# A change to a kernel

A Trainium2 kernel in raw Bass. Each change is traced through the code before it is run; then its result is given, and at the end why.

## The inputs

The reference program's inputs, by name, type and shape:

~~~text
x: float32 [4, 1024, 256]
ctx_1024: float32 [4, 77, 256]
_lenS2: int32 [4]
L0_attn_ln_w: float32 [256]
L0_attn_ln_b: float32 [256]
L0_attn_Wq: float32 [256, 256]
L0_attn_Wk: float32 [256, 256]
L0_attn_Wv: float32 [256, 512]
L0_attn_conv_q: float32 [256, 4]
L0_attn_conv_k: float32 [256, 4]
L0_attn_conv_v: float32 [512, 4]
L0_attn_Wb: float32 [256, 4]
L0_attn_Wa: float32 [256, 4]
L0_attn_A_log: float32 [4]
L0_attn_dt_bias: float32 [4]
L0_attn_Wg: float32 [256, 512]
L0_attn_norm_w: float32 [128]
L0_attn_Wo: float32 [512, 256]
L0_xattn_Wq: float32 [256, 1024]
L0_xattn_Wk: float32 [256, 1024]
L0_xattn_Wv: float32 [256, 1024]
L0_xattn_Wo: float32 [1024, 256]
L0_xattn_q_norm_w: float32 [64]
L0_xattn_k_norm_w: float32 [64]
L0_ffn_router_w: float32 [8, 256]
L0_ffn_gate_w: float32 [8, 256, 512]
L0_ffn_gate_b: float32 [8, 512]
L0_ffn_up_w: float32 [8, 256, 512]
L0_ffn_up_b: float32 [8, 512]
L0_ffn_down_w: float32 [8, 512, 256]
L0_ffn_down_b: float32 [8, 256]
~~~

## The kernel

This version passes the check below. Parts that the changes do not touch are left out, as marked.

~~~python
from contextlib import ExitStack, contextmanager
import numpy as np
import concourse.bass as bass
from concourse import mybir
P = 128
F32 = mybir.dt.float32
I32 = mybir.dt.int32
ALU = mybir.AluOpType
ACT = mybir.ActivationFunctionType
AX_X = mybir.AxisListType.X
BATCH, SEQ, D = 4, 1024, 256
KD = D // P
TILES = BATCH * SEQ // P
BLK = 4
BT = BLK * P
BLOCKS = TILES // BLK
H, HK, HV, TAPS = 4, 64, 128, 4
DK, DV = H * HK, H * HV
QKV = 2 * DK + DV
CHUNKS = SEQ // P
EPS = 1e-5
NORM_EPS = 1e-6
G_BETA, G_CUM, G_END, G_NEG, G_ALL = 0, H, 2 * H, 3 * H, 4 * H
GATES = 4 * H + 2
# ... lines 25 to 31 stand in the diff
FT = (TILES * P * 2) // P + NE - 1
REGION = TILES + 1
C_ID, C_LE, C_GT, C_GE, C_ONE = 0, P, 2 * P, 3 * P, 4 * P
HP = P // 2
C_LEV = 5 * P
# ... lines 37 to 46 left out
def constants():
# ... lines 48 to 56 left out
        at = C_LEV + n * HP // 2
        c[:, at:at + HP // 2] = (r // (2 * s) == k[:, :HP // 2] // s) & (r % (2 * s) >= s)
    one, other = np.arange(256) // 16, np.arange(256) % 16
# ... lines 60 to 80 left out
def project_stage(nc, a, s):
    with ExitStack() as ctx:
        sb = lambda n, shape: ctx.enter_context(nc.sbuf_tensor(n, shape, F32))
        bank = lambda n: ctx.enter_context(nc.psum_tensor(n, [P, 512], F32))
# ... lines 85 to 148 left out
        ss_done = sem("ss_done")
# ... lines 150 to 173 left out
        def _(sp):
            sp.dma_start(xin[0][:], x_v[0]).then_inc(x_in[0], 16)
            sp.dma_start(con[:], a["consts"]).then_inc(weights_in, 16)
            for k, w in enumerate((a["L0_attn_Wq"], a["L0_attn_Wk"], a["L0_attn_Wv"])):
                lo = (0, DK, 2 * DK)[k]
# ... lines 179 to 184 left out
            for k, w in enumerate((a["L0_attn_conv_q"], a["L0_attn_conv_k"], a["L0_attn_conv_v"])):
                lo, n = (0, DK // P, 2 * DK // P)[k], w.shape[0] // P
# ... lines 187 to 191 left out
            for k, w in enumerate((a["L0_attn_A_log"], a["L0_attn_dt_bias"])):
                sp.dma_start(head_row[:, k, :],
                             w.rearrange("(a h) -> a h", a=1).broadcast_to([P, H])).then_inc(weights_in, 16)
# ... lines 195 to 218 left out
        def _(pool):
# ... lines 220 to 222 left out
            with pool.Fori(0, BLOCKS // 2) as i:
                for b in range(2):
                    n = i * 2 + b
                    for k in range(2):
                        pool.wait_ge(tok_taken[0], n * (NCT // 2) + k + 1)
                        pool.wait_ge(tok_taken[1], n * (NCT // 2) + k + 1)
                        pool.wait_ge(ss_done, n)
# ... lines 230 to 307 left out
        def _(act):
# ... lines 309 to 315 left out
            def x_out(n, b):
                act.wait_ge(xT_done, n + 1)
                for c in range(KD):
                    nc.scalar.activation(xnT[b][:, c, :], ps_x[c][:], ACT.Identity,
                                         bias=ln_wb[:, 1, c:c + 1],
                                         scale=ln_wb[:, 0, c:c + 1]).then_inc(xnT_done, 1)
# ... lines 322 to 324 left out
            with act.Fori(0, BLOCKS // 2) as i:
                for b in range(2):
# ... lines 327 to 334 left out
                    def take_tokens(m):
# ... lines 336 to 338 left out
                        nc.scalar.activation(tok[b][:, :, m * P:(m + 1) * P],
                                             ps_t[m % 2][:].rearrange("p (t c) -> p t c", t=BLK),
                                             ACT.Copy).then_inc(tok_taken[m % 2], 1)
                    for j in range(NCT + 4):
                        if j < NCT:
# ... lines 344 to 346 left out
                            nc.scalar.activation(conv_y[j % 4][:], ps_j[j % 2][:], ACT.Copy,
                                                 scale=taps[:, j, TAPS - 1:TAPS]).then_inc(proj_taken[j % 2], 1)
# ... lines 349 to 359 left out
                        if j == NCT + 1:
                            block_sd(n + 2)
                            act.wait_ge(ss_done, n + 1)
# ... lines 363 to 366 left out
            nc.scalar.activation(sm[:, 2], sm[:, 1], ACT.Exp, scale=-1.0).then_inc(exps_done, 1)
# ... lines 368 to 372 left out
            sums = ps_ba[:, 0:3 * P].rearrange("p (k t h) -> p k t h", k=3, h=H)
            nc.scalar.activation(sm[:, 5], sums[:, 0], ACT.Exp).then_inc(cum_exp, 1)
            nc.scalar.activation(gb[:, :, G_CUM:G_CUM + H], sums[:, 0], ACT.Exp).then_inc(sums_exp, 1)
            nc.scalar.activation(sm[:, 1], sums[:, 1], ACT.Exp).then_inc(sums_exp, 1)
            for r in range(2):
                half = slice(r * HK, (r + 1) * HK)
# ... lines 379 to 382 left out
            nc.scalar.activation(aT[:], ps_g[:, 0:P], ACT.Copy).then_inc(step_sb, 1)
            act.wait_ge(step_sb, 1)
            nc.scalar.activation(aT[:, 0:1], aT[:, 0:1], ACT.Copy, scale=0.0).then_inc(aT_done, 1)
            act.wait_ge(cum_turned, 1)
            nc.scalar.activation(cT[:], ps_g[:, P:2 * P], ACT.Copy).then_inc(cT_done, 1)
        @block.vector
        def _(dve):
# ... lines 390 to 402 left out
            def normalise(n, b):
                dve.wait_ge(sd_done, n + 1)
                nc.vector.reciprocal(rstd[:], rstd[:]).then_inc(rstd_done, 1)
# ... lines 406 to 410 left out
            def logits_out(n):
# ... lines 412 to 414 left out
                nc.vector.tensor_copy(kept, logit if isinstance(n, int) else logit.unsqueeze(1)).then_inc(ba_sb, 1)
            def gates_out():
# ... lines 417 to 429 left out
                nc.vector.reciprocal(gb[:, :, G_BETA:G_BETA + H], sm[:, 0]).then_inc(beta_done, 1)
# ... lines 431 to 452 left out
            with dve.Fori(0, BLOCKS // 2) as i:
                for b in range(2):
# ... lines 455 to 470 left out
                    nc.vector.tensor_reduce(ss[:], sq[:].rearrange("p t (h d) -> p t h d", d=HK), AX_X,
                                            ALU.add).then_inc(ss_done, 1)
                    dve.wait_ge(norm_sd, n + 1)
                    nc.vector.reciprocal(rn[:], rn[:]).then_inc(norm_r, 1)
# ... lines 475 to 480 left out
def delta_stage(nc, a, s):
    with ExitStack() as ctx:
        sb = lambda n, shape: ctx.enter_context(nc.sbuf_tensor(n, shape, F32))
        sem = ctx.enter_context(stage_semaphores(nc))
        G, R, HALF = range(BATCH), range(2), range(2)
        per = lambda n, shape: [sb(f"{n}{b}", shape) for b in G]
# ... lines 487 to 498 left out
        NB, LANE = P // B0, B0 * B0
# ... lines 500 to 520 left out
        S = per("S", [P, 2, HV])
# ... lines 522 to 551 left out
        half = lambda k: slice(HP * k, HP * k + HP)
        at = lambda c, b: c * BATCH + b + 1
        LEVS, SLOTS = (4, 5), 16
# ... lines 555 to 564 left out
        def run(new, ready, tail, after=None, rest=None):
# ... lines 566 to 581 left out
        def _(sp):
# ... lines 583 to 602 left out
            def diagonals_out(c, par):
                sp.wait_ge(pk_done, at(c, BATCH - 1))
# ... lines 605 to 611 left out
            def inverses_out(c):
# ... lines 613 to 618 left out
                for k, t, out in ((1, XT16, t_out), (0, X16, u_out)):
                    for n in range(NB):
                        part, lo = slice(n * B0, (n + 1) * B0), n % (NB // 2) * B0
                        sp.dma_start(image[k, part, :, lo:lo + B0].rearrange("r u c -> u r c"),
                                     t[part, 0:LANE].rearrange("u (r c) -> u r c", r=B0)).then_inc(out, 16)
            def inverses_in(c):
                if c:
                    sp.wait_ge(z6_done, at(c - 1, BATCH - 1))
                sp.wait_ge(t_out, (c + 1) * NB * 16)
                sp.dma_start(T_all[:], image[1]).then_inc(t_in, 16)
                if c:
                    sp.wait_ge(y6_done, at(c - 1, BATCH - 1))
# ... lines 631 to 665 left out
        def _(pool):
            nc.gpsimd.memset(eps[:], EPS).then_inc(set_up, 1)
            for t in (U_all, T_all):
                nc.gpsimd.memset(t[:], 0.0).then_inc(set_up, 1)
            for b in G:
                nc.gpsimd.memset(S[b][:], 0.0).then_inc(set_up, 1)
                for k in R:
                    nc.gpsimd.memset(UF[k][b][:], 0.0).then_inc(set_up, 1)
            def diagonal(c, b):
                pool.wait_ge(qk_in[b], c * 80 + 80)
                if c:
                    pool.wait_ge(pq_done, at(c, b) - BATCH)
                nc.gpsimd.tensor_tensor(
# ... lines 679 to 681 left out
                    ident.unsqueeze(1).unsqueeze(1).broadcast_to([P, 2, 2, P]), ALU.mult).then_inc(diag_done, 1)
            def decayed(c, b, par):
# ... lines 684 to 686 left out
                nc.gpsimd.tensor_tensor(qkgT[par][b][:].rearrange("p (w t) j -> p w t j", w=2),
                                        qkT[b][:].rearrange("p (w t) j -> p w t j", w=2),
                                        grow[b][:].unsqueeze(1).broadcast_to([P, 2, 2, P]), ALU.mult).then_inc(qkg_done, 1)
# ... lines 690 to 719 left out
        def _(pe):
            pe.wait_ge(weights_in, 32)
            pe.wait_ge(set_up, 3 + 3 * BATCH)
            def products(c, w, free, crossed, done):
                def round_of(pair, k):
                    for t in range(2):
                        for b, r in ((pair[0], k), (pair[1], 1 - k)):
                            rows = half(r)
# ... lines 728 to 752 left out
            def ready(f, c, par):
# ... lines 754 to 789 left out
                if f in X_AT:
                    lev, some = X_AT[f]
                    for b in some:
                        pe.wait_ge(y_sb, lat(c, lev, b))
                        for k in range(H):
                            for r in HALF:
                                lo = 4 * HP + k * HP if lev < LEVS[-1] else k * P + r * HP
# ... lines 797 to 877 left out
        def _(act):
            act.wait_ge(weights_in, 32)
            act.wait_ge(set_up, 3 + 3 * BATCH)
            def new(f, c, par):
                if f in (1, 2):
                    for b in (FIRST, SECOND)[f - 1]:
# ... lines 884 to 886 left out
                        nc.scalar.activation(flat(qkT[b]), M[b][:], ACT.Copy).then_inc(qkT_sb, 1)
            def ready(f, c, par):
                if f in X_AT:
                    lev, some = X_AT[f]
                    for b in some:
                        act.wait_ge(x_done, lat(c, lev, b))
                        if lev < LEVS[-1]:
                            nc.scalar.activation(flat(U[b]), M[b][:, 4 * HP:8 * HP], ACT.Copy).then_inc(x_sb, 1)
# ... lines 895 to 900 left out
                if f in Y6_AT:
                    for b in Y6_AT[f]:
                        act.wait_ge(y6_done, at(c, b))
                        nc.scalar.activation(UF[par][b][0:HP, :, HP:P],
                                             M[b][0:HP, 0:4 * HP].rearrange("p (k j) -> p k j", k=H), ACT.Copy,
                                             scale=-1.0).then_inc(u12_sb, 1)
            def updates_out(c, b):
                act.wait_ge(u_done, at(c, b))
                nc.scalar.activation(flat(u[b]), A[b % 2], ACT.Copy).then_inc(u_sb, 1)
# ... lines 910 to 920 left out
            def gated_out(c, b):
                act.wait_ge(ogT_done, at(c, b))
                nc.scalar.activation(flat(ogT[b]), A[b % 2], ACT.Copy, scale=norm_w[:, 0:1]).then_inc(ogT_sb, 1)
# ... lines 924 to 926 left out
            def normed(c, b):
                act.wait_ge(sh_done, at(c, b))
                nc.scalar.activation(x1t[b][:], x1t[b][:], ACT.Identity, bias=shift[b][:, 0:1],
                                     scale=rstd[b][:, 0:1]).then_inc(x1_done, 1)
# ... lines 931 to 943 left out
        def _(dve):
# ... lines 945 to 970 left out
            def each(v, m, left, right):
                shape = [P, m, m, m]
                for q in range(B0 // (2 * m)):
                    last = nc.vector.tensor_tensor(
# ... lines 975 to 1050 left out
            def gated(c, b):
                dve.wait_ge(rs_sd, at(c, b))
                nc.vector.reciprocal(ssum[b][:], ssum[b][:]).then_inc(rs_done, 1)
# ... lines 1054 to 1072 left out
            def norm_terms(c, b):
                dve.wait_ge(sd_done, at(c, b))
                nc.vector.reciprocal(rstd[b][:], rstd[b][:]).then_inc(r_done, 1)
# ... lines 1076 to 1083 left out
                if f == 7:
                    residual(c, b)
                if f == 9:
                    norm_terms(c, b)
            def after(f, c, par, b):
# ... lines 1089 to 1094 stand in the diff
        bank = lambda n: ctx.enter_context(nc.psum_tensor(n, [P, 512], F32))
        sem = ctx.enter_context(stage_semaphores(nc))
        XJ = XW // P
        G = range(BATCH)
        per = lambda n, shape: [sb(f"{n}{b}", shape) for b in G]
        con = s["con"]
        w_k = sb("xw_k", [P, KD, XW])
        w_v = sb("xw_v", [P, KD, XW])
        w_o = sb("xw_o", [P, XJ, D])
        nw = sb("xnw", [P, 2])
        eps = sb("eps3", [P, 1])
        cx = sb("cx", [P, BATCH, D])
        cxT = sb("cxT", [P, KD, BATCH, CTX])
        k_sb = per("k_sb", [P, XW])
        k_sq = sb("k_sq", [P, XW])
# ... lines 1110 to 1116 stand in the diff
        madd = sb("madd3", [P, BATCH, CTX])
        blank = sb("blank3", [P, NE * REGION, ENT])
        ps_c = [bank(f"ps_c{h}") for h in range(2)]
        ps_k = [bank(f"ps_k{h}") for h in range(2)]
        ps_v = [bank(f"ps_v{h}") for h in range(2)]
        ps_kT = [bank(f"ps_kT{h}") for h in range(2)]
        (ctx_in, weights_in, wv_in, set_up, nw_done, cxT_done, cxT_sb, k_done, vT_done, k_out, sq_done, ss_done,
         sd_done, r_done, rm_done, len_done, valid_done, m_half, madd_done, k_scaled, kT_done, kT_sb, vT_sb,
         vw_done, vw_low, vw_high, stored, blank_set) = [
            sem(f"c_{n}") for n in
            ("ctx_in weights_in wv_in set_up nw_done cxT_done cxT_sb k_done vT_done k_out sq_done ss_done sd_done "
# ... lines 1128 to 1130 left out
        PAIRS = XJ // 2
# ... lines 1132 to 1134 left out
        def _(sp):
            sp.dma_start(cx[0:CTX], a["ctx_1024"].rearrange("b p d -> p b d")).then_inc(ctx_in, 16)
            sp.dma_start(w_k[:], a["L0_xattn_Wk"].rearrange("(k p) n -> p k n", p=P)).then_inc(weights_in, 16)
            sp.dma_start(ctx_len[:], a["_lenS2"].rearrange("(a b) -> a b", a=1).broadcast_to([P, BATCH])
                         ).then_inc(weights_in, 16)
            for k, w in enumerate((a["L0_xattn_q_norm_w"], a["L0_xattn_k_norm_w"])):
                for r in range(2):
                    sp.dma_start(nw[r * XD:(r + 1) * XD, k:k + 1], w.rearrange("(p a) -> p a", a=1)
# ... lines 1143 to 1149 left out
            for b in G:
                sp.wait_ge(kT_sb, 2 * b + 2)
                sp.dma_start(s["kT"][b], kT[b][:]).then_inc(stored, 16)
                sp.wait_ge(vw_low, PAIRS * (b + 1))
                sp.wait_ge(vw_high, PAIRS * (b + 1))
                sp.dma_start(s["vw"][b].rearrange("(h k) d -> k h d", k=CTX), vw[b][0:CTX]).then_inc(stored, 16)
            sp.wait_ge(stored, 16 * (2 + 2 * BATCH))
# ... lines 1157 to 1164 stand in the diff
                                    float(2 * TILES * P), None, ALU.add).then_inc(blank_set, 1)
            nc.gpsimd.tensor_scalar(blank[:, :, 2], con[:, C_COL:C_COL + 1].broadcast_to([P, NE * REGION]), 0.0, None,
                                    ALU.add).then_inc(blank_set, 1)
        @block.tensor
        def _(pe):
            pe.wait_ge(ctx_in, 16)
            for b in G:
                for c in range(KD):
                    lo = ((b % 2) * KD + c) * P
                    mm = pe.transpose(ps_c[b // 2][:, lo:lo + CTX], cx[0:CTX, b, c * P:(c + 1) * P],
# ... lines 1175 to 1194 left out
            def values_out(b, m):
# ... lines 1196 to 1199 left out
                for k in range(2):
                    j = 2 * m + k
                    for r in range(2):
                        mm = pe.matmul(vw_banks(b, m)[r][0:CTX, k * D:(k + 1) * D],
                                       vT[r * XD:(r + 1) * XD, j, b, :], w_o[r * XD:(r + 1) * XD, j, :],
                                       start=True, stop=True)
                mm.then_inc(vw_done, 1)
            for b in G:
# ... lines 1208 to 1217 left out
                values(2 * b + 1)
            pe.wait_ge(vT_sb, XJ)
            for b in G:
                keys_turned(b)
                for m in range(PAIRS):
# ... lines 1223 to 1229 stand in the diff
                nc.scalar.activation(cxT[:, :, 2 * h:2 * h + 2].rearrange("p c b j -> p b c j"),
                                     ps_c[h][:].rearrange("p (b c j) -> p b c j", b=2, c=KD)[:, :, :, 0:CTX],
                                     ACT.Copy).then_inc(cxT_sb, 1)
            for b in G:
                act.wait_ge(k_done, b + 1)
                for h in range(2):
                    nc.scalar.activation(k_sb[b][0:CTX, h * 512:(h + 1) * 512], ps_k[h][0:CTX, :], ACT.Copy
                                         ).then_inc(k_out, 1)
                act.wait_ge(k_out, 2 * b + 2)
                if b:
                    act.wait_ge(ss_done, b)
                nc.scalar.activation(k_sq[0:CTX, :], k_sb[b][0:CTX, :], ACT.Square).then_inc(sq_done, 1)
            for b in G:
                act.wait_ge(ss_done, b + 1)
                nc.scalar.activation(ss[b][0:CTX, :], ss[b][0:CTX, :], ACT.Sqrt, bias=eps[0:CTX, 0:1], scale=1.0 / XD
                                     ).then_inc(sd_done, 1)
# ... lines 1246 to 1260 stand in the diff
        def _(dve):
            dve.wait_ge(weights_in, 16 * 6)
            nc.vector.tensor_tensor(nw[:, 0:1], nw[:, 0:1], nw[:, 1:2], ALU.mult).then_inc(nw_done, 1)
            nc.vector.tensor_scalar(len_f[:], ctx_len[:], 1.0, None, ALU.mult).then_inc(len_done, 1)
            dve.wait_ge(len_done, 1)
            nc.vector.tensor_tensor(valid[:], con[:, C_COL:C_COL + 1].broadcast_to([P, BATCH]), len_f[:], ALU.is_lt
                                    ).then_inc(valid_done, 1)
            for b in G:
                nc.vector.tensor_scalar(madd[:, b], con[:, C_IOTA:C_IOTA + CTX], len_f[:, b:b + 1], None, ALU.is_lt
                                        ).then_inc(m_half, 1)
            dve.wait_ge(m_half, BATCH)
            nc.vector.tensor_scalar(madd[:], madd[:], -1.0, 1e30, ALU.add, ALU.mult).then_inc(madd_done, 1)
            dve.wait_ge(valid_done, 1)
            def scaled(b):
                dve.wait_ge(sd_done, b + 1)
                nc.vector.reciprocal(ss[b][0:CTX, :], ss[b][0:CTX, :]).then_inc(r_done, 1)
# ... lines 1277 to 1280 left out
                v = k_sb[b][0:CTX, :].rearrange("p (h d) -> p h d", d=XD)
                nc.vector.tensor_tensor(v, v, ss[b][0:CTX, :].unsqueeze(2).broadcast_to([CTX, XH, XD]), ALU.mult
                                        ).then_inc(k_scaled, 1)
            for b in G:
                for j in (2 * b, 2 * b + 1):
                    dve.wait_ge(vT_done, j + 1)
                    nc.vector.tensor_copy(vT[:, j].rearrange("p b k -> p (b k)"), ps_v[j % 2][:, 0:BATCH * CTX]
                                          ).then_inc(vT_sb, 1)
                dve.wait_ge(sq_done, b + 1)
                nc.vector.tensor_reduce(ss[b][0:CTX, :], k_sq[0:CTX, :].rearrange("p (h d) -> p h d", d=XD), AX_X,
                                        ALU.add).then_inc(ss_done, 1)
            for b in G:
# ... lines 1293 to 1299 stand in the diff
    with ExitStack() as ctx:
        sb = lambda n, shape: ctx.enter_context(nc.sbuf_tensor(n, shape, F32))
        bank = lambda n: ctx.enter_context(nc.psum_tensor(n, [P, 512], F32))
        sem = ctx.enter_context(stage_semaphores(nc))
        T, R = range(BLK), range(2)
# ... lines 1305 to 1311 stand in the diff
        x2_v = s["x2"].rearrange("(n t) p d -> n p t d", t=BLK)
        con = s["con"]
        late, last = s["late"][:], s["last"][:]
        QN, XN, WN, VN = XJ * BT, KD * BT, KD * XW, KCH * D
        w_q = last[:, QN:QN + WN].rearrange("p (c n) -> p c n", c=KD)
        w_r = sb("w_r", [P, KD, NE])
# ... lines 1318 to 1324 stand in the diff
        qT = [r[:, 0:QN].rearrange("p (j t) -> p j t", j=XJ) for r in (late, last)]
        q2 = late[:, QN:2 * QN].rearrange("p (j t) -> p j t", j=XJ)
        ss = sb("ss4", [P, BT])
        rq = sb("rq", [P, BLK, XH])
        sc = two("sc", [P, KEYS])
        mx = two("mx", [P, XH])
        den = two("den", [P, XH])
        aT = two("aT", [P, KCH, P])
# ... lines 1333 to 1351 left out
        of = sb("of4", [P, FT, NE])
# ... lines 1353 to 1355 left out
        mv = sb("mv4", [P, BLK, 2])
        rstd = sb("rstd4", [P, BLK])
        shift = sb("shift4", [P, BLK])
        S = [bank(f"xS{k}") for k in range(3)]
# ... lines 1360 to 1377 stand in the diff
        def rows(c):
            return min(P, KEYS - c * P)
        @block.sync
        def _(sp):
            sp.dma_start(xq, x1_v[0]).then_inc(xq_in, 16)
            sp.dma_start(w_q, a["L0_xattn_Wq"].rearrange("(k p) n -> p k n", p=P)).then_inc(wq_in, 16)
            def load_kv(b):
                k = b % 2
                sp.dma_start(kT[k][:], s["kT"][b]).then_inc(kv_in, 16)
                sp.dma_start(madd[k][:], s["madd"][b]).then_inc(kv_in, 16)
                sp.dma_start(vw[k][:, 0:KCH - 1, :], s["vw"][b, 0:(KCH - 1) * P].rearrange("(c p) d -> p c d", p=P)
                             ).then_inc(kv_in, 16)
                sp.dma_start(vw[k][0:rows(KCH - 1), KCH - 1, :], s["vw"][b, (KCH - 1) * P:KEYS]).then_inc(kv_in, 16)
# ... lines 1391 to 1399 left out
            for n in range(BLOCKS):
# ... lines 1401 to 1406 left out
                if n % 2 == 0 and n // 2 + 1 < BATCH:
# ... lines 1408 to 1410 left out
                if n:
                    store_x2(n - 1)
                if 1 <= n <= 4:
                    load_experts_early(sp, a, s, (2 * n - 2, 2 * n - 1))
# ... lines 1415 to 1421 stand in the diff
        @block.gpsimd
        def _(pool):
            nc.gpsimd.memset(eps[:, 0:1], EPS).then_inc(set_up, 1)
            nc.gpsimd.memset(eps[:, 1:2], XD * EPS).then_inc(set_up, 1)
            nc.gpsimd.memset(ent[:], 0.0).then_inc(set_up, 1)
            nc.gpsimd.memset(ids[:], 0.0).then_inc(set_up, 1)
            pool.wait_ge(set_up, 4)
            nc.gpsimd.memset(ent[:, :, 0, 3], 1.0).then_inc(set_up, 1)
            for t in T:
                for k in R:
                    nc.gpsimd.tensor_scalar(ids[:, t, k, 1:2], con[:, C_COL:C_COL + 1],
                                            float((k * TILES + t) * P), None, ALU.add).then_inc(set_up, 1)
                nc.gpsimd.tensor_scalar(ids[:, t, :, 2], con[:, C_COL:C_COL + 1].broadcast_to([P, 2]), float(t * P), None,
                                        ALU.add).then_inc(set_up, 1)
            for e in range(NE):
                nc.gpsimd.memset(cum[:, BLK, e:e + 1], float(e * REGION * P)).then_inc(set_up, 1)
            nc.gpsimd.tensor_scalar(k128[:], con[:, C_IOTA:C_IOTA + TILES], float(P), None, ALU.mult).then_inc(set_up, 1)
# ... lines 1439 to 1445 left out
            def add_mask(g):
# ... lines 1447 to 1449 left out
                pool.wait_ge(sc_taken, 3 * g + 3)
                nc.gpsimd.tensor_tensor(v, v, madd[b % 2][:].unsqueeze(1).broadcast_to([P, XH, CTX]), ALU.add
                                        ).then_inc(masked, 1)
            def normed(g):
                v = heads(sc[g % 2][:])
# ... lines 1455 to 1457 left out
            for n in range(BLOCKS):
                for t in T:
                    g = n * BLK + t
                    normed(g)
                    if g + 1 < TILE_N:
# ... lines 1463 to 1467 left out
            pool.wait_ge(list_out, 16 * BLOCKS * BLK * 2)
        @block.tensor
        def _(pe):
            def x1_turned(m):
# ... lines 1472 to 1478 stand in the diff
                mm.then_inc(x1T_done, 1)
            def queries(m, j):
                if j == 0:
                    pe.wait_ge(x1T_sb, m * KD + KD)
                if m or j:
                    pe.wait_ge(q_sb, m * XJ + j)
# ... lines 1485 to 1487 left out
            def square_sums(m):
                pe.wait_ge(q2_done, m * XJ + XJ)
                if m >= 2:
                    pe.wait_ge(x2T_sb, (m - 1) * 2)
                for j in range(XJ):
# ... lines 1493 to 1495 left out
                mm.then_inc(ss_done, 1)
            def sums_turned(m):
                pe.wait_ge(ss_sb, m + 1)
                for t in T:
                    mm = pe.transpose(X[:, t * P:(t + 1) * P], ss[:, t * P:(t + 1) * P], ident)
                mm.then_inc(ssT_done, 1)
            def scores(g, rider=None):
                n, t = g // BLK, g % BLK
                b = n // 2
# ... lines 1505 to 1520 stand in the diff
                    pe.wait_ge(scaled, g + 1)
                if u >= 2:
                    pe.wait_ge(tr_taken, u - 1)
                for c in range(*TR_C[k]):
                    i = c - TR_C[k][0]
                    mm = pe.transpose(TB[u % 2][0:rows(c), i * P:(i + 1) * P], sc[g % 2][:, c * P:c * P + rows(c)], ident)
                mm.then_inc(tr_done, 1)
            def attended(g):
# ... lines 1529 to 1532 left out
                for c in range(KCH):
                    mm = pe.matmul(O[:, (g % 2) * D:(g % 2 + 1) * D], aT[g % 2][0:rows(c), c, :],
                                   vw[b % 2][0:rows(c), c, :], start=c == 0, stop=c == KCH - 1)
# ... lines 1536 to 1574 left out
            for n in range(BLOCKS):
                for t in T:
# ... lines 1577 to 1593 left out
                    if g + 2 < TILE_N:
                        rider = None
                        if t == 2 and n:
                            rider = lambda to, m=n - 1: logits(m, to)
                        if t == 0 and n >= 2:
                            rider = lambda to, m=n - 2: counts(m, to)
# ... lines 1600 to 1621 left out
        def _(act):
            def x1_out(m):
                act.wait_ge(x1T_done, m + 1)
                for c in range(KD):
                    nc.scalar.activation(x1T[:, c, :], (Q, X)[c][:], ACT.Copy).then_inc(x1T_sb, 1)
            def query_out(m, j):
                act.wait_ge(q_done, m * XJ + j + 1)
                nc.scalar.activation(qT[m % 2][:, j, :], Q[:], ACT.Copy).then_inc(q_sb, 1)
                if m:
                    act.wait_ge(ss_done, m)
                act.wait_ge(q_sb, m * XJ + j + 1)
                nc.scalar.activation(q2[:, j, :], qT[m % 2][:, j, :], ACT.Square).then_inc(q2_done, 1)
            def sums_out(m):
                act.wait_ge(ss_done, m + 1)
                if m:
                    act.wait_ge(ssT_done, m)
                nc.scalar.activation(ss[:], X[:], ACT.Sqrt, bias=eps[:, 1:2]).then_inc(ss_sb, 1)
            def exponentials(g):
                act.wait_ge(sub_done, g + 1)
                nc.scalar.activation(sc[g % 2][:], sc[g % 2][:], ACT.Exp).then_inc(exp_done, 1)
            def weights_out(g, k):
# ... lines 1643 to 1646 left out
                lo, hi = TR_C[k]
                if k < 2:
                    nc.scalar.activation(aT[g % 2][:, lo:hi, :], TB[u % 2][:].rearrange("p (c j) -> p c j", j=P),
                                         ACT.Copy).then_inc(tr_taken, 1)
# ... lines 1651 to 1658 left out
            def x2_norm(n):
                act.wait_ge(sh_done, n + 1)
                for t in T:
                    z = nc.scalar.activation(x2t[:, t, :], x2t[:, t, :], ACT.Identity, bias=shift[:, t:t + 1],
                                             scale=rstd[:, t:t + 1])
                z.then_inc(x2_done, 1)
            def x2_out_of_psum(n, k):
                act.wait_ge(x2T_done, n * 2 + k + 1)
                nc.scalar.activation(x2T[:, 2 * k:2 * k + 2], X[:].rearrange("p (t c j) -> p t c j", c=KD, j=P),
                                     ACT.Copy).then_inc(x2T_sb, 1)
# ... lines 1669 to 1671 left out
            act.wait_ge(set_up, 2)
# ... lines 1673 to 1721 left out
        def _(dve):
# ... lines 1723 to 1735 left out
            def top_two(m):
# ... lines 1737 to 1740 left out
                one = pr[:].unsqueeze(3).broadcast_to([P, BLK, NE, NE])
# ... lines 1742 to 1757 left out
            def entries(m):
                dve.wait_ge(counted, m + 1)
                if m == 0:
                    dve.wait_ge(set_up, SET_UP)
# ... lines 1762 to 1779 left out
            def tile_list():
                link(V.tensor_tensor(ct[:], cum[:, BLK], con[:, C_REG:C_REG + NE], ALU.subtract))
                link(V.tensor_tensor(many[:], ct[:].unsqueeze(2).broadcast_to([P, NE, TILES]),
                                     k128[:].unsqueeze(1).broadcast_to([P, NE, TILES]), ALU.is_gt))
                link(V.tensor_reduce(nt[:], many[:], AX_X, ALU.add))
                link(V.tensor_tensor_scan(ct[:], con[:, C_ONE:C_ONE + NE], nt[:], 0.0, ALU.mult, ALU.add))
                link(V.tensor_tensor(of[:], con[:, C_IOTA:C_IOTA + FT].unsqueeze(2).broadcast_to([P, FT, NE]),
                                     ct[:].unsqueeze(1).broadcast_to([P, FT, NE]), ALU.is_ge))
                link(V.tensor_reduce(off[:], of[:], AX_X, ALU.add))
                link(V.tensor_tensor(of[:], of[:], nt[:].unsqueeze(1).broadcast_to([P, FT, NE]), ALU.mult))
# ... lines 1790 to 1794 left out
                V.tensor_copy(s["tile_r"][:], skip[:]).then_inc(listed, 1)
                V.tensor_copy(s["tile_e"][:], off[:]).then_inc(listed, 1)
            def rq_out(m):
                dve.wait_ge(ssT_done, m + 1)
# ... lines 1799 to 1822 stand in the diff
                dve.wait_ge(masked, g + 1)
                nc.vector.tensor_reduce(mx[g % 2][:], v, AX_X, ALU.max).then_inc(mx_done, 1)
                dve.wait_ge(mx_done, g + 1)
                nc.vector.tensor_tensor(v, v, over_keys(mx[g % 2][:]), ALU.subtract).then_inc(sub_done, 1)
            def sums(g):
                dve.wait_ge(exp_done, g + 1)
                if g >= 2:
                    dve.wait_ge(scaled, g - 1)
                nc.vector.tensor_reduce(den[g % 2][:], heads(sc[g % 2][:]), AX_X, ALU.add).then_inc(sum_done, 1)
                dve.wait_ge(sum_done, g + 1)
                nc.vector.reciprocal(den[g % 2][:], den[g % 2][:]).then_inc(den_done, 1)
# ... lines 1834 to 1853 left out
            def norm_terms(n):
                dve.wait_ge(sd_done, n + 1)
                nc.vector.reciprocal(rstd[:], rstd[:]).then_inc(r_done, 1)
# ... lines 1857 to 1864 left out
            for n in range(BLOCKS):
                for t in T:
# ... lines 1867 to 1880 left out
                    if g + 2 < TILE_N:
                        rider = None
                        if t == 2 and n:
                            rider = lambda frm, m=n - 1: logits_out(m, frm)
                        if t == 0 and n >= 2:
                            rider = lambda frm, m=n - 2: counts_out(m, frm)
# ... lines 1887 to 1917 left out
def load_experts_late(eng, a, s):
# ... lines 1919 to 1921 left out
    eng.dma_start(s["b_d"], a["L0_ffn_down_b"].unsqueeze(0).broadcast_to([P, NE, D])).then_inc(s["late_in"], 16)
# ... lines 1923 to 1926 left out
def expert_stage(nc, a, s):
    with ExitStack() as ctx:
        sb = lambda n, shape, dt=F32: ctx.enter_context(nc.sbuf_tensor(n, shape, dt))
        bank = lambda n: ctx.enter_context(nc.psum_tensor(n, [P, 512], F32))
        sem = ctx.enter_context(stage_semaphores(nc))
        R, Q, W = range(4), range(2), range(8)
# ... lines 1933 to 1935 left out
        rows = [sb(f"rows6_{q}", [P, ENT]) for q in W]
# ... lines 1937 to 1960 left out
        def _(sp):
            for j in range(FT):
# ... lines 1963 to 1966 left out
                sp.dma_start(rows[q][:], lists[bass.ds(r, 1)].rearrange("n p c -> (n p) c")).then_inc(rows_in[q], 16)
# ... lines 1968 to 2081 left out
        def _(dve):
            def indices(j):
# ... lines 2084 to 2087 left out
                nc.vector.tensor_copy(idx[q][:], rows[q][:, 1:3]).then_inc(idx_done, 1)
# ... lines 2089 to 2127 left out
def final_stage(nc, a, s, out):
    with ExitStack() as ctx:
# ... lines 2130 to 2141 left out
        set_up, st_done, mv_done, sd_done, r_done, sh_done, z_sum, z_done, z_out = [
            sem(f"f_{n}") for n in "set_up st_done mv_done sd_done r_done sh_done z_sum z_done z_out".split()]
# ... lines 2144 to 2155 left out
        def _(pool):
            nc.gpsimd.memset(eps[:], EPS).then_inc(set_up, 1)
        @block.scalar
        def _(act):
            act.wait_ge(set_up, 1)
            def finish(n):
                act.wait_ge(sh_done, n + 1)
                for t in T:
                    last = nc.scalar.activation(z[n][:, t, :], z[n][:, t, :], ACT.Identity, bias=shift[n][:, t:t + 1],
                                                scale=rstd[n][:, t:t + 1])
# ... lines 2166 to 2175 left out
        def _(dve):
            def norm_terms(n):
                dve.wait_ge(sd_done, n + 1)
                nc.vector.reciprocal(rstd[n][:], rstd[n][:]).then_inc(r_done, 1)
# ... lines 2180 to 2195 left out
def build(nc, a, out):
    dram = lambda n, shape: nc.dram_tensor(n, shape, F32, kind="Internal").ap()
    s = {
        "qkvg": dram("qkvg", [TILES, P, QKV + DV]),
        "gb": dram("gb", [TILES, P, GATES]),
        "step": dram("step", [TILES * H, P]),
        "cum": dram("cum", [TILES * H, P]),
# ... lines 2203 to 2209 stand in the diff
        "y": dram("y", [2 * TILES + 1, P, D]),
        "list": dram("list", [NE * REGION * P, ENT]),
    }
    with ExitStack() as kept, stage_semaphores(nc) as sem:
        sb = lambda n, shape, dt=F32: kept.enter_context(nc.sbuf_tensor(n, shape, dt))
# ... lines 2215 to 2220 left out
        with ExitStack() as experts:
# ... lines 2222 to 2226 left out
            s["last"] = ex("last", [P, XW // P * BT + KD * XW + (XH * CTX + P - 1) // P * D])
# ... lines 2228 to 2251 left out
~~~

## The check

Each version is built for the chip and then run in the instruction-level simulator with its race detector on. The run must end, and the outputs must be finite and agree with the reference within bounds. A version can fail by a data race, a semaphore race, a deadlock, NaN or inf, wrong values, a read of memory that it has not written, or a refusal by the build. The simulator fills memory that was never written with NaN and refuses most reads of bytes that still belong to an earlier tile.

## Change 1, to the kernel above

~~~diff
--- before.py
+++ after.py
@@ -25,7 +25,7 @@
 DECAY_FLOOR = -200.0
 XH, XD, CTX = 16, 64, 77
 XW = XH * XD
-KC = CTX + CTX % 2
+X_RUN = 6
 NE, FF = 8, 512
 FK = FF // P
 ENT = 4
@@ -1089,6 +1089,9 @@
                 if f == 3:
                     gated(c, b)
             run(new, ready, tail, after, rest)
+def slots(j, r, n=1):
+    lo = r * X_RUN + j if j < X_RUN else 2 * X_RUN + r * (XW // P - X_RUN) + j - X_RUN
+    return slice(lo, lo + n)
 def context_stage(nc, a, s):
     with ExitStack() as ctx:
         sb = lambda n, shape: ctx.enter_context(nc.sbuf_tensor(n, shape, F32))
@@ -1110,7 +1113,7 @@
         vT = sb("vT3", [P, XJ, BATCH, CTX])
         vw = per("vw3_", [P, XH, D])
         ss = per("ss3_", [P, XH])
-        kT = per("kT3_", [P, XJ, 2, KC])
+        kT = per("kT3_", [P, XJ, CTX])
         ctx_len = ctx.enter_context(nc.sbuf_tensor("ctx_len", [P, BATCH], I32))
         len_f = sb("len_f", [P, BATCH])
         valid = sb("valid", [P, BATCH])
@@ -1157,8 +1160,6 @@
         @block.gpsimd
         def _(pool):
             nc.gpsimd.memset(eps[:], EPS).then_inc(set_up, 1)
-            for b in G:
-                nc.gpsimd.memset(kT[b][:], 0.0).then_inc(set_up, 1)
             nc.gpsimd.memset(blank[:], 0.0).then_inc(blank_set, 1)
             pool.wait_ge(blank_set, 1)
             nc.gpsimd.tensor_scalar(blank[:, :, 1], con[:, C_COL:C_COL + 1].broadcast_to([P, NE * REGION]),
@@ -1223,7 +1224,7 @@
                     values_out(b, m)
         @block.scalar
         def _(act):
-            act.wait_ge(set_up, 1 + BATCH)
+            act.wait_ge(set_up, 1)
             act.wait_ge(nw_done, 1)
             for h in range(2):
                 act.wait_ge(cxT_done, h + 1)
@@ -1246,15 +1247,13 @@
             for b in G:
                 act.wait_ge(kT_done, b + 1)
                 for h in range(2):
-                    for r in range(2):
-                        rows = slice(r * XD, (r + 1) * XD)
-                        y = nc.scalar.activation(kT[b][rows, 4 * h:4 * h + 4, r, 0:CTX],
-                                                 ps_kT[h][rows, :].rearrange("p (c j) -> p c j", c=4)[:, :, 0:CTX],
-                                                 ACT.Copy, scale=nw[rows, 0:1])
+                    y = nc.scalar.activation(kT[b][:, 4 * h:4 * h + 4, :],
+                                             ps_kT[h][:].rearrange("p (c j) -> p c j", c=4)[:, :, 0:CTX],
+                                             ACT.Copy, scale=nw[:, 0:1])
                     y.then_inc(kT_sb, 1)
                 for m in range(PAIRS):
                     act.wait_ge(vw_done, b * PAIRS + m + 1)
-                    nc.scalar.activation(vw[b][0:CTX, 4 * m:4 * m + 3:2, :],
+                    nc.scalar.activation(vw[b][0:CTX, slots(2 * m, 0, 2), :],
                                          vw_banks(b, m)[0][0:CTX, :].rearrange("p (k d) -> p k d", d=D), ACT.Copy
                                          ).then_inc(vw_low, 1)
         @block.vector
@@ -1293,7 +1292,7 @@
                 scaled(b)
                 for m in range(PAIRS):
                     dve.wait_ge(vw_done, b * PAIRS + m + 1)
-                    nc.vector.tensor_copy(vw[b][0:CTX, 4 * m + 1:4 * m + 4:2, :],
+                    nc.vector.tensor_copy(vw[b][0:CTX, slots(2 * m, 1, 2), :],
                                           vw_banks(b, m)[1][0:CTX, :].rearrange("p (k d) -> p k d", d=D)
                                           ).then_inc(vw_high, 1)
 def cross_stage(nc, a, s):
@@ -1305,7 +1304,7 @@
         XJ = XW // P
         KEYS = XH * CTX
         KCH = (KEYS + P - 1) // P
-        SB_J = ((0, 3), (3, 6), (6, 8))
+        SB_H = ((0, X_RUN), (X_RUN, 2 * X_RUN), (2 * X_RUN, XH))
         TR_C = ((0, 4), (4, 8), (8, KCH))
         two = lambda n, shape: [sb(f"{n}{k}", shape) for k in R]
         x1_v = s["x1"].rearrange("(n t) p d -> n p t d", t=BLK)
@@ -1318,7 +1317,7 @@
         eps = sb("eps4", [P, 2])
         xq = late[:, 2 * QN + XN:2 * QN + XN + BLK * D].rearrange("p (t d) -> p t d", t=BLK)
         xr = sb("xr4", [P, BLK, D])
-        kT = two("kT4_", [P, XJ, 2, KC])
+        kT = two("kT4_", [P, XJ, CTX])
         vw = [last[:, QN + WN:QN + WN + VN].rearrange("p (c d) -> p c d", d=D), sb("vw4_1", [P, KCH, D])]
         madd = two("madd4_", [P, CTX])
         x1T = late[:, 2 * QN:2 * QN + XN].rearrange("p (c t) -> p c t", c=KD)
@@ -1360,18 +1359,18 @@
         TB = [bank(f"xT{k}") for k in R]
         Q, X, O = bank("xQ"), bank("xX"), bank("xO")
         names = ("steps shifted exped picked counted placed list_out seen listed wq_in wr_in set_up xq_in xr_in kv_in x2_out x1T_done x1T_sb q_done q_sb q2_done "
-                 "ss_done ss_sb ssT_done rq_half rq_done sc_done sc_taken masked mx_done sub_done exp_done sum_done "
+                 "ss_done ss_sb ssT_done rq_part sc_even sc_odd sc_rest sc_crossed sc_taken masked mx_done sub_done exp_done sum_done "
                  "den_done scaled tr_done tr_taken at_done y_done st_done mv_done sd_done r_done sh_done x2_done "
                  "x2T_done x2T_sb lg_done lg_sb cn_done").split()
         (steps, shifted, exped, picked, counted, placed, list_out, seen, listed, wq_in, wr_in, set_up, xq_in, xr_in, kv_in, x2_out, x1T_done, x1T_sb, q_done, q_sb, q2_done,
-         ss_done, ss_sb, ssT_done, rq_half, rq_done, sc_done, sc_taken, masked, mx_done, sub_done, exp_done, sum_done,
+         ss_done, ss_sb, ssT_done, rq_part, sc_even, sc_odd, sc_rest, sc_crossed, sc_taken, masked, mx_done, sub_done, exp_done, sum_done,
          den_done, scaled, tr_done, tr_taken, at_done, y_done, st_done, mv_done, sd_done, r_done, sh_done, x2_done,
          x2T_done, x2T_sb, lg_done, lg_sb, cn_done) = [sem(f"x_{n}") for n in names]
         block = ctx.enter_context(nc.Block())
         ident = con[:, C_ID:C_ID + P]
         heads = lambda t: t.rearrange("p (h c) -> p h c", c=CTX)
         over_keys = lambda t: t.unsqueeze(2).broadcast_to([P, XH, CTX])
-        RIDE = 4 * KC + 8
+        RIDE = 4 * CTX + 12
         SET_UP = 5 + 3 * BLK + NE + 1
         JOBS = {0: (3, 4, 5), 1: (6, 7), 2: (0,), 3: (1, 2)}
         TILE_N = BLOCKS * BLK
@@ -1415,7 +1414,8 @@
                 if n == BLOCKS - 1:
                     sp.wait_ge(ss_done, BLOCKS)
                     load_experts_late(sp, a, s)
-                    sp.wait_ge(sc_done, 3 * TILE_N)
+                    sp.wait_ge(sc_odd, TILE_N)
+                    sp.wait_ge(sc_rest, TILE_N)
                     load_experts_last(sp, a, s)
             store_x2(BLOCKS - 1)
             sp.wait_ge(x2_out, 16 * BLOCKS)
@@ -1472,7 +1472,7 @@
                 pe.wait_ge(xq_in, m * 16 + 16)
                 if m:
                     pe.wait_ge(q_sb, m * XJ)
-                    pe.wait_ge(rq_done, m)
+                    pe.wait_ge(rq_part, 3 * m)
                 for c in range(KD):
                     for t in T:
                         mm = pe.transpose((Q, X)[c][:, t * P:(t + 1) * P], xq[:, t, c * P:(c + 1) * P], ident)
@@ -1505,16 +1505,27 @@
                 if t == 0:
                     pe.wait_ge(q_sb, n * XJ + XJ)
                     pe.wait_ge(kv_in, b * 64 + 64)
-                for k, (lo, hi) in enumerate(SB_J):
-                    if g:
-                        pe.wait_ge(sc_taken, 3 * (g - 1) + k + 1)
-                    for j in range(lo, hi):
-                        mm = pe.matmul(S[k][:, (j - lo) * 2 * KC:(j - lo + 1) * 2 * KC],
-                                       qT[n % 2][:, j, t * P:(t + 1) * P],
-                                       kT[b % 2][:, j].rearrange("p r c -> p (r c)"), start=True, stop=True)
-                    if k == 2 and rider:
-                        mm = rider(S[2][:, RIDE:RIDE + 2 * BLK * NE])
-                    mm.then_inc(sc_done, 1)
+                def one(j, r):
+                    half = slice(r * XD, (r + 1) * XD)
+                    bank, lo = (0, 1)[r] if j < X_RUN else 2, slots(j, r).start
+                    at = (lo - SB_H[bank][0]) * CTX
+                    return pe.matmul(S[bank][:, at:at + CTX], qT[n % 2][half, j, t * P:(t + 1) * P],
+                                     kT[b % 2][half, j, :], start=True, stop=True)
+                if g:
+                    pe.wait_ge(sc_taken, 3 * g)
+                for i in range(XJ):
+                    if i == X_RUN:
+                        pe.wait_ge(sc_crossed, g + 1)
+                    even = one(i, 0)
+                    odd = one((i + X_RUN) % XJ, 1)
+                    if i == XJ - X_RUN - 1:
+                        odd.then_inc(sc_crossed, 1)
+                    if i == X_RUN - 1:
+                        even.then_inc(sc_even, 1)
+                odd.then_inc(sc_odd, 1)
+                if rider:
+                    even = rider(S[2][:, RIDE:RIDE + 2 * BLK * NE])
+                even.then_inc(sc_rest, 1)
             def weights_turned(g, k):
                 u = 3 * g + k
                 if k == 0:
@@ -1799,24 +1810,23 @@
                 if m:
                     dve.wait_ge(sc_taken, 3 * BLK * m)
                 sums = X[:].rearrange("p (t g i) -> p t g i", t=BLK, i=32)
-                for k in range(2):
-                    nc.vector.reciprocal(rq[:, :, 8 * k:8 * k + 8].rearrange("p t (g r) -> p t g r", r=2),
-                                         sums[:, :, :, 2 * k:2 * k + 2]).then_inc((rq_half, rq_done)[k], 1)
+                for j, n, lo, span in ((0, 4, 0, X_RUN), (4, X_RUN - 4, 0, X_RUN), (X_RUN, XJ - X_RUN, 2 * X_RUN, XJ - X_RUN)):
+                    to = rq[:, :, lo:lo + 2 * span].rearrange("p t (r g) -> p t g r", r=2)
+                    nc.vector.reciprocal(to[:, :, j % X_RUN:j % X_RUN + n, :],
+                                         sums[:, :, j % 4:j % 4 + n, 2 * (j // 4):2 * (j // 4) + 2]).then_inc(rq_part, 1)
             def scaled_out(g, rider=None):
                 n, t = g // BLK, g % BLK
                 if t == 0:
-                    dve.wait_ge(rq_half, n + 1)
-                    dve.wait_ge(rq_done, n + 1)
+                    dve.wait_ge(rq_part, 3 * n + 3)
                 if g >= 2:
                     dve.wait_ge(tr_done, 3 * g - 3)
-                for k, (lo, hi) in enumerate(SB_J):
-                    w = 2 * (hi - lo)
-                    dve.wait_ge(sc_done, 3 * g + k + 1)
+                for k, (lo, hi) in enumerate(SB_H):
+                    dve.wait_ge((sc_even, sc_odd, sc_rest)[k], g + 1)
                     if k == 2 and rider:
                         rider(S[2][:, RIDE:RIDE + 2 * BLK * NE])
-                    nc.vector.tensor_tensor(heads(sc[g % 2][:])[:, 2 * lo:2 * hi, :],
-                                            S[k][:, 0:w * KC].rearrange("p (h c) -> p h c", c=KC)[:, :, 0:CTX],
-                                            rq[:, t, 2 * lo:2 * hi].unsqueeze(2).broadcast_to([P, w, CTX]), ALU.mult
+                    nc.vector.tensor_tensor(heads(sc[g % 2][:])[:, lo:hi, :],
+                                            S[k][:, 0:(hi - lo) * CTX].rearrange("p (h c) -> p h c", c=CTX),
+                                            rq[:, t, lo:hi].unsqueeze(2).broadcast_to([P, hi - lo, CTX]), ALU.mult
                                             ).then_inc(sc_taken, 1)
             def maximum(g):
                 v = heads(sc[g % 2][:])
@@ -2203,7 +2213,7 @@
         "lanes": dram("lanes", [P, 256]),
         "image": dram("image", [2, P, BATCH * H, HP]),
         "x1": dram("x1", [TILES, P, D]),
-        "kT": dram("kT", [BATCH, P, XW // P, 2, KC]),
+        "kT": dram("kT", [BATCH, P, XW // P, CTX]),
         "vw": dram("vw", [BATCH, XH * CTX, D]),
         "madd": dram("madd", [BATCH, P, CTX]),
         "x2": dram("x2", [TILES, P, D]),
~~~

### Trace

1. The hunks in order.
 - Constants: `KC` goes and `X_RUN = 6` comes.
 - `slots(j, r, n)` is new and gives head slots.
 - Context stage: `kT` shrinks from `[P, XJ, 2, KC]` to `[P, XJ, CTX]`. Its four memsets go and the ACT wait becomes `set_up` 1. The copy from `ps_kT` becomes one full-partition ACTIVATE per `h`. `vw` writes go through `slots`.
 - Cross stage: `SB_J` becomes `SB_H` and `kT4_` shrinks. Semaphores `rq_half rq_done sc_done` become `rq_part sc_even sc_odd sc_rest sc_crossed`. `RIDE` is rewritten.
 - SP waits on `sc_odd` and `sc_rest` before `load_experts_last`.
 - `x1_turned` waits on `rq_part`.
 - `scores` issues K=64 matmuls into banks S[0..2].
 - `rq_out` has three reciprocals out of X, and `scaled_out` reads the banks by slot range.
 - DRAM `kT` shrinks.

2. Slots. With XW // P = 8, `slots(j,0)` for j=0..5 is 0..5 and `slots(j,1)` is 6..11. For j=6,7, r=0 gives 12,13 and r=1 gives 14,15, so all sixteen are covered once. For `vw`, m=0,1,2 with r=0 writes 0:2, 2:4, 4:6, and m=3 writes 12:14. With r=1 it writes 6:8, 8:10, 10:12, 14:16. Since `X_RUN` is even, no pair straddles the break. Bank column group k holds j=2m+k, which matches the order inside each slice.

3. Removed memsets. Does anything still read unwritten `kT` bytes? The new ACTIVATE writes all 128 partitions, j in 4h..4h+3 and all 77 columns, for h=0,1, so the whole tile is written before `kT_sb` reaches 2b+2, which SP awaits. The remaining `set_up` increment visible on Pool is the eps memset, so the ACT wait of 1 is met. The source `ps_kT[h][:]` sliced to 77 of each 128 columns was read on both partition halves before, so the same bytes are read.

4. Bank sizes. S[0] and S[1] hold 6 × 77 = 462 fp32, below 512. S[2] holds 4 × 77 = 308. `RIDE` = 308 + 12 = 320, against the old 4 × 78 + 8 = 320, and the rider ends at 384. All fit one bank.

5. Row tiles in `scores`. r=0 uses partitions 0..63 and r=1 uses 64..127, so they are different row tiles, and the Trainium skill's PSUM page says two of those must not write one bank together. Do they meet?
 - i=0: (0,0) to S[0] and (6,1) to S[2].
 - i=1: (1,0) to S[0] and (7,1) to S[2], with `sc_crossed` incremented.
 - i=2..5: evens 2..5 to S[0], with `sc_even` at i=5; odds 0..3 to S[1].
 - i=6: PE waits `sc_crossed` g+1, then (6,0) to S[2] and (4,1) to S[1].
 - i=7: (7,0) to S[2] and (5,1) to S[1].
 S[2] is the only bank used by both row tiles, and `pe.wait_ge(sc_crossed, g + 1)` parts them. The offset `(lo - SB_H[bank][0]) * CTX` gives columns 0..3 × 77 there.

6. Signals. `sc_even` rides on the last r=0 write of S[0], and `sc_odd` on (5,1), the last r=1 write of S[1]. `sc_rest` rides on (7,0) or on the rider's last matmul, and S[2]'s odd writes were already waited for by PE. Each rises once per g, and `sc_crossed` needs only (7,1) of the same g, so no cycle appears. The next g waits `sc_taken` 3g, which covers all three bank reads. The riders' bodies are left out.

7. SP waits. `sc_odd` and `sc_rest` at 32 cover the last reads of `qT[1]` by both row tiles, since `sc_rest` follows the earlier even matmuls of the same row tile. `load_experts_last` is held until then.

8. `rq_part`. Three increments per m make 3n+3 the right wait for `scaled_out` and 3m the right one for `x1_turned`. The name list and the tuple agree in order, and the net change is two semaphores.

9. The reciprocals of `rq_out`. The view is `sums = X[:].rearrange("p (t g i) -> p t g i", t=BLK, i=32)`, which has four dims [128, 4, 4, 32]. The removed code indexed it with four subscripts, `sums[:, :, :, 2 * k:2 * k + 2]`, giving [128, 4, 4, 2]. It placed head 8k+2g+r, that is j=4k+g, at group g, column 2k+r. The new read should therefore pick g from j % 4 and i from 2(j // 4).

10. What does the new read pick? The line is `sums[:, j % 4:j % 4 + n, 2 * (j // 4):2 * (j // 4) + 2]`, with three subscripts on four dims. The first range therefore falls on t, the second on g, and i stays whole at 32.
 - Part (0, 4, 0, 6): t 0:4, g 0:2, i 0:32, so the input is [128, 4, 2, 32], 256 elements per partition. The output `to[:, :, 0:4, :]`, with `to` = rq[:, :, 0:12] as [128, 4, 6, 2], is [128, 4, 4, 2], 32 elements.
 - Part (4, 2, 0, 6): input t 0:2, g 2:4, giving [128, 2, 2, 32], 128 elements. Output `to[:, :, 4:6, :]` is [128, 4, 2, 2], 16 elements.
 - Part (6, 2, 12, 2): j % 4 = 2, so t 2:4, g 2:4, again 128 elements. Output `to[:, :, 0:2, :]` is [128, 4, 2, 2], 16 elements.

11. Could the shapes be reconciled? A reciprocal is elementwise, so input and output must name equally many elements, and no dim of size 1 is there to broadcast. All three parts mismatch, by a factor of 8 each. The Trainium skill's page on DVE scalar operands and state adds that the writes of an instruction must match the dst pattern's count exactly. The mismatch is fixed by shapes alone, so it is met while the instruction is being made, ahead of any schedule.

12. Other places. `heads(sc)[:, lo:hi, :]` against S[k] viewed as [128, hi-lo, 77] and `rq[:, t, lo:hi]` broadcast over 77 agree for widths 6, 6, 4. The K=64 operands share partition halves, both 0..63 or both 64..127, so their row positions are legal.

13. Weighing. Slots, banks, row-tile ordering and semaphore counts all close. The remaining fault is the missing subscript on `sums`, certain on every schedule and first met when the cross stage is traced. The likeliest form is a refusal of the reciprocal for unequal operand shapes. Should the builder let it through, wrong `rq` scales would follow, which is much less likely.

Verdict before the run: the build refuses it (chance of passing: 3 in 100).

### Result

The version passed the check. It also gave the right result on a Trainium2 chip.

## Why change 1 passed

A near version failed with a data race:

~~~text
RaceCondition: Single-core race (core 0)
WRITE(last) without proper synchronization with prior op READ(last) which is PE instruction #5307, but this WRITE is only synchronized with PE instructions through #5306. The current op is SDMA packets on HWDGE queue of SP (qSPDynamicHW) engines 0,1,2,3,4,5,6,7,8,9,10,11,12,13,14,15 (#607 on engine 0).
Prior Instruction I-11700 :  PE Matmult out=[dt.float32@xS1_set+385:[[512, 128], [1, 77]]] in=[dt.float32@kT4_1_set+39809:[[616, 64], [1, 77]], dt.float32@last_set+560000:[[8704, 64], [1, 128]]] start_tensor_calc=True stop_tensor_calc=True tile_size=(64, 128) tile_position=(64, 0)  update:S[x_sc_odd]++1
[cut]
~~~

From that version to this one:

~~~diff
--- before.py
+++ after.py
@@ -1415,4 +1415,5 @@
                     sp.wait_ge(ss_done, BLOCKS)
                     load_experts_late(sp, a, s)
+                    sp.wait_ge(sc_odd, TILE_N)
                     sp.wait_ge(sc_rest, TILE_N)
                     load_experts_last(sp, a, s)
~~~

The likeliest place to break is the reuse of `last`. `qT[1]` is `last[:, 0:QN]`, and `load_experts_last` overwrites `last` by DMA. In the final tile, g = 31, n = 7, so `scores` reads `qT[1]` and `kT4_1`.

At i = 7 the code issues `even = one(i, 0)`, which is (7,0), then the odd matmul (5,1). Tile 31 has t = 3 and so no rider, and `even.then_inc(sc_rest, 1)` therefore sits on (7,0), one matmul before the last. `odd.then_inc(sc_odd, 1)` sits on the last.

The near version waited only for `sc_rest`. Its message shows this: the write is ordered through PE #5306, while the read left open is #5307, at `xS1_set+385` = 5 × 77, tile position (64, 0), updating `x_sc_odd`. That is (5,1).

The added `sp.wait_ge(sc_odd, TILE_N)` waits for that matmul. The deciding rule, from code and message: a wait on a matmul's increment covers that matmul and earlier ones, not a later one. `sc_rest` is kept too.

Inside `scores`, `pe.wait_ge(sc_crossed, g + 1)` parts the two row tiles that write S[2], as the skill's PSUM page requires. The near version on a chip: not run.

The trace in hindsight. Step 9 is right: it derives the ranges that the read needs. Steps 10, 11 and 13 and the verdict are wrong. They took the new `sums[...]` read as dropping a dim, gave 256 input elements against 32, and called it certain. Such a reciprocal could not have given the right result, and the version passed in the simulator and on the chip, so that reading cannot be what executes.

The intent was checkable from the printed ranges. `j % 4:j % 4 + n` is exactly the group range that step 9 derived, and `2 * (j // 4):2 * (j // 4) + 2` the inner one. With t whole, each input is [128, 4, n, 2] for n = 4, 2, 2, equal to `to[:, :, j % X_RUN:j % X_RUN + n, :]`. The trace never tested that alignment.

Step 7 did visit the wait that matters and closed it rightly, yet did not say that `sc_rest` alone would miss (5,1), which is issued after (7,0).

To carry over. When one completion semaphore is split over interleaved matmuls and a DMA reuses their operand's memory, check that the DMA waits for the increment on the matmul issued last, not merely the one named as the rest.
